# A change to a kernel

A Trainium2 kernel in raw Bass. Each change is traced through the code before it is run; then its result is given, and at the end why.

## The inputs

The reference program's inputs, by name, type and shape:

~~~text
x: float32 [4, 512, 256]
ctx_1024: float32 [4, 512, 256]
g_xattn: float32 [2]
g_ffn: float32 [2]
L0_xattn_W_q: float32 [256, 256]
L0_xattn_W_k: float32 [256, 256]
L0_xattn_W_v: float32 [256, 256]
L0_xattn_W_o: float32 [256, 256]
L0_ffn_scores: float32 [1024, 8]
L0_ffn_expert_weights: float32 [1024, 2]
L0_ffn_expert_indices: int32 [1024, 2]
L0_ffn_w1: float32 [8, 256, 1024]
L0_ffn_w2: float32 [8, 1024, 256]
L0_ffn_bias: float32 [256]
L1_xattn_Wq: float32 [256, 256]
L1_xattn_bq: float32 [256]
L1_xattn_Wk: float32 [256, 256]
L1_xattn_bk: float32 [256]
L1_xattn_Wv: float32 [256, 256]
L1_xattn_bv: float32 [256]
L1_xattn_Wo: float32 [256, 256]
L1_xattn_bo: float32 [256]
L1_ffn_w_gate: float32 [768, 256]
L1_ffn_w_up: float32 [768, 256]
L1_ffn_w_down: float32 [256, 768]
~~~

## The kernel

This version passes the check below. Parts that the changes do not touch are left out, as marked.

~~~python
from contextlib import ExitStack
import numpy as np
import concourse.bass as bass
from concourse import mybir
F32 = mybir.dt.float32
BF16 = mybir.dt.bfloat16
I32 = mybir.dt.int32
U32 = mybir.dt.uint32
ALU = mybir.AluOpType
ACT = mybir.ActivationFunctionType
AX = mybir.AxisListType
P = 128
D = 256
KC = D // P
B, S = 4, 512
NT = B * S // P
TB = S // P
# ... lines 18 to 26 left out
QF = 768
QC = QF // P
BLOCK = 32
# ... lines 30 to 33 left out
MAGIC = 1.5 * 2.0 ** 23
QMAX = 32767.0
TINY = 1e-12
A_MAX, S_X, F_X, S_U, F_U, S_G, F_G, S_2, F_2, S_O, F_O, OUT_F, UNIT, T0, T1 = (0, *range(2, 16))
PIECES = QC * 2
BANKS = QC * B
SIGS = 4
SIG_MAX = 65535.0 / 65536.0
SIG_MAGIC = 1.5 * 2.0 ** 23 / 65536.0
def build_program(nc, io, out):
    with ExitStack() as ctx:
        def sb(name, shape, dt=F32):
            return ctx.enter_context(nc.sbuf_tensor(name, shape, dt))
        def sem(name):
            return ctx.enter_context(nc.semaphore(name))
        PS = ctx.enter_context(nc.psum_tensor("PS", [P, 8, 512], F32))
        BIG = sb("BIG", [P, 32768])
        KSt = sb("KSt", [P, 4 * G * S], BF16)
        Pt = sb("Pt", [P, 4096])
        X = sb("X", [P, NT, D])
        VS = sb("VS", [P, NG, TB, G, DK + 1])
        OT = sb("OT", [P, 2, S])
        TT = sb("TT", [P, 2, D])
        WO = sb("WO", [P, KC, D])
        identf = sb("identf", [P, P])
# ... lines 59 to 62 left out
        tg = sb("tg", [P, 4])
# ... lines 64 to 74 left out
        MR = sb("MR", [PARTS * G, 2, S], BF16)
# ... lines 76 to 80 left out
        magic = sb("magic", [P, 2])
# ... lines 82 to 86 left out
        before = sb("before", [P, ROUTED, E])
# ... lines 88 to 91 left out
        rti = [sb(f"rti{i}", [P, E], I32) for i in range(2)]
        upto = sb("upto", [P, E])
        ex = [sb(f"ex{i}", [1, SLOT_TILES + 1]) for i in range(2)]
        tile_no = sb("tile_no", [P, SLOT_TILES + 1], I32)
        tile_f = sb("tile_f", [P, SLOT_TILES + 1])
        sc = sb("sc", [P, 16])
# ... lines 98 to 103 stand in the diff
        QS = BIG[:, 28672:32768].bitcast(BF16).rearrange("p (g h t) -> p g h t", g=NG, h=G)
        KS = KSt[:, :].rearrange("p (g h t) -> p g h t", g=NG, h=G)
        OALL = BIG[:, 24576:28672].rearrange("p (i n) -> p i n", i=NT)
        at = 0
        CT = BIG[:, at:at + 4096].rearrange("p (c t) -> p c t", c=KC); at += 4096
        XNT = BIG[:, at:at + 1024].rearrange("p (c t) -> p c t", c=KC); at += 1024
        PT = BIG[:, at:at + 3072].bitcast(BF16).rearrange("p (j r t) -> p j r t", j=4, r=PARTS); at += 3072
        VB = BIG[:, at:at + TB * H * (DK + 1)].rearrange("p (t h d) -> p t h d", t=TB, h=H); at += TB * H * (DK + 1)
        RB = BIG[:, at:at + 1024].rearrange("p (j t) -> p j t", j=2); at += 1024
        AW = BIG[:, at:at + 1536].rearrange("p (c n) -> p c n", c=3 * KC); at += 1536
        BV = BIG[:, at:at + D]; at += D
        BQK = BIG[:, at:at + 4]; at += 4
        TGBO = BIG[:, at:at + D]; at += D
        assert at <= E * KC * FF
        assert E * KC * FF <= 24576 - 3 * QC * D
        XN = Pt[:, :].rearrange("p (i n) -> p i n", i=NT)
        XF = BIG[:, 3 * QC * D:3 * QC * D + NT * D].rearrange("p (i n) -> p i n", i=NT)
        PP = Pt[:, :].rearrange("p (q h t) -> p q h t", q=4, h=2)
        qk_dram = nc.dram_tensor("qk_parts", (2, 2, B, NG, PARTS, G * DK, S), BF16).ap()
        v_dram = nc.dram_tensor("v_rows", (2, B, P, TB, H, DK + 1), F32).ap()
        ones_dram = nc.dram_tensor("ones_rows_kept", (PARTS, NG, G, S), BF16).ap()
# ... lines 125 to 138 left out
        dve_link = sem("dve_link")
# ... lines 140 to 179 left out
        gate_int = sem("gate_int")
# ... lines 181 to 203 left out
        qwt_turned = sem("qwt_turned")
        qwt_ready = sem("qwt_ready")
        col_max = sem("col_max")
        max_spread = sem("max_spread")
        nx_ready = sem("nx_ready")
        nx_turned = sem("nx_turned")
# ... lines 210 to 216 stand in the diff
        qw_step = sem("qw_step")
        up_magic = sem("up_magic")
# ... lines 219 to 224 stand in the diff
        prod_done = sem("prod_done")
        dn_done = sem("dn_done")
        y_final = sem("y_final")
        stored = sem("stored")
        block = ctx.enter_context(nc.Block())
        def moe_buffers():
# ... lines 231 to 239 left out
        def quant_buffers():
            return dict(
                raw=BIG[:, 24576 - 3 * QC * D:24576],
                wt=BIG[:, 0:3 * QC * D],
                up=BIG[:, 16896:29184].rearrange("p (c t) -> p c t", c=QC),
                gate=BIG[:, 4608:16896].rearrange("p (c t) -> p c t", c=QC),
                xt=KSt[:, :].bitcast(F32).rearrange("p (c t) -> p c t", c=KC),
                sig=Pt[:, :].rearrange("p (q n) -> p q n", q=SIGS),
            )
        def quant_weight(k):
            w = Q["raw"][:, k * QC * D:(k + 1) * QC * D]
            return w, w.rearrange("p (b n) -> p b n", n=BLOCK), QC * D // BLOCK
        M = moe_buffers()
        Q = quant_buffers()
        def bank(i, k=1):
            return PS[:, i:i + k, :].rearrange("p a b -> p (a b)")
        ST = [bank(0, 2), bank(2, 2)]
        PV = bank(6)
        RING = [bank(4), bank(5), bank(7)]
# ... lines 259 to 269 left out
        def link(eng, ins):
            linked[0] += 1
            ins.then_inc(dve_link, 1)
            eng.wait_ge(dve_link, linked[0])
        def wait(eng, s, value):
            if not isinstance(value, int) or value > 0:
                eng.wait_ge(s, value)
# ... lines 277 to 281 left out
        def over_tiles(eng, body):
            with eng.Fori(0, (SLOT_TILES - 3) // 2) as m:
                for q in range(2):
                    body(m, q, None)
            for t in range(SLOT_TILES - 3, SLOT_TILES):
                body(t // 2, t % 2, t)
        assert SLOT_TILES % 2 == 1
# ... lines 289 to 302 stand in the diff
        FFN_A, FFN_B, FFN_C = range(0, 6), range(6, 12), range(12, NT)
        def x_tiles(some):
            return [x_tile(1, i) for i in some]
        def x_tile(layer, i):
            return TB * ORDER[layer][i // TB] + i % TB
        NORMS = [("first", range(NT)), ("moe", range(ROUTED)), ("rest", range(ROUTED, NT)), ("back0", range(TB)),
# ... lines 309 to 313 left out
        assert B * TB == NT and ROUTED == 2 * TB
# ... lines 315 to 318 left out
        def load_layer(eng, layer):
            eng.dma_start(AW, io["attn_w"][layer, 0:3].rearrange("w (c p) n -> p (w c) n", p=P)).then_inc(aw_in, 16)
            for b in ORDER[layer]:
                eng.dma_start(CT[:, :, b * S:(b + 1) * S],
                              io["ctx_t"][:, b * S:(b + 1) * S].rearrange("(c p) t -> p c t", p=P)).then_inc(ct_in[b], 16)
                if b == ORDER[layer][0]:
# ... lines 325 to 328 left out
        def _(sp):
# ... lines 330 to 429 left out
            for i in range(NT):
                sp.wait_ge(y_final, i + 1)
                sp.dma_start(out[i // TB, (i % TB) * P:(i % TB + 1) * P, :], X[:, i, :]).then_inc(stored, 16)
            sp.wait_ge(stored, 16 * NT)
        @block.gpsimd
        def _(gp):
            gp.memset(identf[:, :], 0.0).then_inc(gp_consts, 1)
# ... lines 437 to 439 left out
            gp.memset(magic[:, 0:1], MAGIC).then_inc(gp_consts, 1)
            gp.memset(magic[:, 1:2], -MAGIC).then_inc(gp_consts, 1)
# ... lines 442 to 449 left out
            gp.tensor_copy(identb[:, :], identf[:, :]).then_inc(consts, 1)
# ... lines 451 to 458 left out
            def prep(layer):
                for n in range(B * layer, B * layer + B):
                    for j in range(4):
                        gp.wait_ge(mid_done, 4 * n + j + 1)
                        gp.tensor_tensor(part_of(j, 2), RB[:, j % 2, :], part_of(j, 1),
                                         ALU.subtract).then_inc(lo_done, 1)
# ... lines 465 to 467 left out
            def split_max(n, g):
# ... lines 469 to 471 left out
                wait(gp, max_turned, s)
                gp.tensor_tensor(MP[:, :, 0, :], MX[:, q, :, :], zero, ALU.subtract).then_inc(max_link, 1)
                gp.wait_ge(max_link, 3 * s + 1)
                gp.tensor_tensor(MD[:, :, :], MX[:, q, :, :], MP[:, :, 0, :], ALU.subtract).then_inc(max_link, 1)
                gp.wait_ge(max_link, 3 * s + 2)
                gp.tensor_tensor(MP[:, :, 1, :], MD[:, :, :], zero, ALU.subtract).then_inc(max_link, 1)
                gp.wait_ge(max_link, 3 * s + 3)
                gp.tensor_tensor(MP[:, :, 2, :], MD[:, :, :], MP[:, :, 1, :], ALU.subtract).then_inc(max_parts, 1)
# ... lines 480 to 490 left out
            def load_experts(n, g, first, last):
# ... lines 492 to 495 left out
                elif g == 1:
                    gp.dma_start(xs_dram.rearrange("(t p) n -> p t n", p=P),
                                 zrow[:, :].unsqueeze(1).to_broadcast([P, SLOT_TILES + 1, D])).then_inc(zeroed, 16)
            assert B == 4 and E == 2 * NG
# ... lines 500 to 514 left out
            for i in range(NT):
                if i == 0:
                    gp.wait_ge(x_upd, NT)
                gp.tensor_tensor(X[:, i, :], X[:, i, :], bias_row[:, :], ALU.add).then_inc(biased, 1)
# ... lines 519 to 525 left out
            def add_bias(n, g, first, last):
                for i in range(TB * g, TB * g + TB) if first else ():
                    gp.tensor_tensor(X[:, i, :], X[:, i, :], bias_row[:, :], ALU.add).then_inc(biased, 1)
            attention(1, add_bias)
            steps = 0
            for k in range(3):
                gp.wait_ge(w_scales, k + 1)
                w, wb, nb = quant_weight(k)
                factor = ws[:, k, 2, 0:nb].unsqueeze(2).to_broadcast([P, nb, BLOCK])
                scale = ws[:, k, 1, 0:nb].unsqueeze(2).to_broadcast([P, nb, BLOCK])
                gp.tensor_tensor(wb, wb, factor, ALU.mult).then_inc(qw_step, 1)
                for first, op0, second, op1 in ((MAGIC, ALU.add, 1.0, ALU.mult),
                                                (MAGIC + 7.0, ALU.min, MAGIC - 8.0, ALU.max),
                                                (-MAGIC, ALU.add, 1.0, ALU.mult)):
                    steps += 1
                    gp.wait_ge(qw_step, steps)
                    gp.tensor_scalar(w, w, first, second, op0, op1).then_inc(qw_step, 1)
# ... lines 543 to 552 stand in the diff
                gp.tensor_scalar(ap, ap, -MAGIC, 1.0, ALU.add, ALU.mult).then_inc(up_int, 1)
        @block.scalar
        def _(act):
            load_layer(act, 0)
            def norm(name):
                act.wait_ge(ln_var, NORM_NO[name] + 1)
                act.activation(sd[:, :], ve[:, :], ACT.Sqrt).then_inc(ln_sd, 1)
            def prep(layer, after):
                act.wait_ge(ab_in, 48 * (layer + 1))
                for n in range(B * layer, B * layer + B):
                    for j in range(4):
                        which, c = 1 - j // 2, j % 2
                        if j == 2:
                            for tc in range(KC):
                                act.wait_ge(tr_done, KC * n + tc + 1)
                                wait(act, qk_done, 4 * n)
                                act.activation(XNT[:, tc, :], bank(tc), ACT.Copy).then_inc(xnt_evac, 1)
                        act.wait_ge(qk_done, 4 * n + j + 1)
                        wait(act, part_out[j], 32 * n)
                        act.activation(part_of(j, 0), bank(2 + j), ACT.Identity,
                                       bias=BQK[:, 2 * which + c:2 * which + c + 1]).then_inc(hi_done, 1)
                    after(n - B * layer)
            def copy_out(s, q):
                act.wait_ge(pv_done, 4 * (s + 1))
                wait(act, ot_turned, s - 1)
                act.activation(OT[:, q, :], PV, ACT.Copy).then_inc(ot_ready, 1)
            def copy_max(n, g, turned):
                act.wait_ge(max_turned, NG * n + g + 1)
                wait(act, max_rows[(g + 2) % NG], 16 * (n + g // 2))
                act.activation(MR[:, g % 2, :], turned[0:PARTS * G, 0:S // 2].bitcast(BF16),
                               ACT.Copy).then_inc(max_copied, 1)
# ... lines 584 to 586 left out
            def attention(layer):
                copy_max(B * layer, 0, TURNED_MAX)
                load_max_rows(B * layer, 0)
                def batch(n, first, last):
                    for g in range(NG):
                        s = NG * n + g
                        for kc in range(TB):
                            u = 4 * s + kc
                            for half in range(2):
                                act.wait_ge(st_done, 2 * u + half + 1)
                                wait(act, pv_done, u - 1)
                                act.activation(PP[:, 2 * (kc % 2) + half, :, :].rearrange("p h t -> p (h t)"),
                                               ST[half], ACT.Exp, scale=DK ** -0.5).then_inc(exp_done, 1)
# ... lines 600 to 610 left out
            def copy_turned(layer, i, source):
                t = NT * layer + i
                act.wait_ge(tro_done, t + 1)
                wait(act, out_done, t - 1)
                act.activation(TT[:, i % 2, :], bank(source)[:, 0:D], ACT.Copy).then_inc(on_evac, 1)
# ... lines 616 to 623 left out
            act.activation(tg[:, :], gates[:, :], ACT.Tanh).then_inc(tg_ready, 1)
# ... lines 625 to 627 left out
            def expert_tile(m, q, t):
# ... lines 629 to 631 left out
                act.activation(M["ys"][:, q, :], bank(4 + q)[:, 0:D], ACT.Copy).then_inc(ys_ready, 1)
# ... lines 633 to 655 left out
            def copy_weight(k, some):
                for a in some:
                    act.wait_ge(qwt_turned, 3 * k + a + 1)
                    act.activation(Q["wt"][:, k * QC * D + a * 512:k * QC * D + a * 512 + 512], bank(4 + a),
                                   ACT.Copy).then_inc(qwt_ready, 1)
# ... lines 661 to 663 left out
            for p in range(B):
                b = ORDER[1][p]
                for c in range(KC):
                    act.wait_ge(nx_turned, KC * p + c + 1)
                    act.activation(Q["xt"][:, c, b * S:(b + 1) * S], bank(p % 2 * 2 + c), ACT.Copy).then_inc(nxt_ready, 1)
            act.wait_ge(scales, 1)
            act.wait_ge(nxt_ready, KC * B)
            for p in range(B):
                b = ORDER[1][p]
                for c in range(KC):
                    ap = Q["xt"][:, c, b * S:(b + 1) * S]
                    act.activation(ap, ap, ACT.Identity, scale=sc[:, F_X:F_X + 1],
                                   bias=magic[:, 0:1]).then_inc(q_magic, 1)
            def copy_banks(some):
                for k in some:
                    act.wait_ge(ug_done, k + 1)
                    act.activation(ug_place(k), bank(k % 4), ACT.Copy).then_inc(ug_copied, 1)
            copy_weight(1, range(3))
            act.activation(table[:, :], magic[:, 0:1], ACT.Sigmoid)
# ... lines 683 to 706 stand in the diff
                ap = piece(Q["gate"], i)
                act.activation(ap, ap, ACT.Identity, scale=sc[:, F_2:F_2 + 1], bias=magic[:, 0:1]).then_inc(gate_scaled, 1)
                scale_up(range(UP_EARLY + i, min(UP_EARLY + i + 1, PIECES)))
            act.wait_ge(scales, 5)
            for i in range(NT):
                act.activation(tokens(i), tokens(i), ACT.Identity, scale=sc[:, F_O:F_O + 1],
                               bias=magic[:, 0:1]).then_inc(o_scaled, 1)
        @block.vector
        def _(dve):
            def route_slots():
# ... lines 717 to 721 left out
                dve.tensor_tensor(slots[:, :, :], hot[:, :, 0, :], hot[:, :, 1, :], ALU.add).then_inc(onehots, 1)
                dve.wait_ge(ranks, 1)
                dve.tensor_copy(totals[:, :, :].rearrange("p i e -> p (i e)"), bank(1)[:, 0:ROUTED * E])
                dve.tensor_copy(place[:, :, :].rearrange("p i e -> p (i e)"),
                                bank(0)[:, 0:ROUTED * E]).then_inc(ranks_taken, 1)
            def route_tiles():
                dve.wait_ge(ranks_taken, 1)
                link(dve, dve.memset(before[:, 0, :], 0.0))
                for i in range(1, ROUTED):
                    link(dve, dve.tensor_tensor(before[:, i, :], before[:, i - 1, :], totals[:, i - 1, :], ALU.add))
                link(dve, dve.tensor_tensor(rt[0][:, :], before[:, ROUTED - 1, :], totals[:, ROUTED - 1, :], ALU.add))
                link(dve, dve.tensor_scalar(rti[0][:, :], rt[0][:, :], float(P - 1), None, ALU.add))
# ... lines 734 to 736 left out
                for e in range(1, E):
                    link(dve, dve.tensor_tensor(upto[:, e:e + 1], upto[:, e - 1:e], rt[1][:, e:e + 1], ALU.add))
            def route_places():
                link(dve, dve.tensor_tensor(rt[2][:, :], upto[:, :], rt[1][:, :], ALU.subtract))
                link(dve, dve.tensor_scalar(rt[3][:, :], rt[2][:, :], float(P), None, ALU.mult))
                link(dve, dve.tensor_tensor(place[:, :, :], place[:, :, :], before[:, :, :], ALU.add))
                link(dve, dve.tensor_tensor(place[:, :, :], place[:, :, :],
                                            rt[3][:, :].unsqueeze(1).to_broadcast([P, ROUTED, E]), ALU.add))
                for k in range(TOPK):
                    link(dve, dve.tensor_tensor(picked[:, :, :], place[:, :, :], hot[:, :, k, :], ALU.mult))
                    link(dve, dve.tensor_reduce(posf[:, k, :], picked[:, :, :], AX.X, ALU.add))
                    if k == 0:
                        link(dve, dve.tensor_tensor(place[:, :, :], place[:, :, :], hot[:, :, 0, :], ALU.add))
# ... lines 750 to 769 left out
            def norm_var(name):
# ... lines 771 to 773 left out
                dve.tensor_scalar(ve[:, :], mv[:, :, 1], EPS, None, ALU.add).then_inc(ln_var, 1)
# ... lines 775 to 781 left out
            def norm_write(tiles, to):
                for i in tiles:
                    dve.tensor_scalar(to[:, i, :], X[:, i, :], mv[:, i, 0:1], rstd[:, i:i + 1],
                                      ALU.subtract, ALU.mult).then_inc(xn_ready, 1)
            def prep(layer, after):
                dve.wait_ge(ab_in, 48 * (layer + 1))
                dve.wait_ge(gp_consts, 8 + layer)
                for n in range(B * layer, B * layer + B):
                    for j in range(4):
                        which, c = 1 - j // 2, j % 2
                        if j == 2:
                            for t2 in range(2):
                                dve.wait_ge(v_done, 2 * n + t2 + 1)
                                wait(dve, v_out, 16 * n)
# ... lines 796 to 802 left out
                        wait(dve, lo_done, 4 * n + j - 1)
                        dve.scalar_tensor_tensor(RB[:, j % 2, :], bank(2 + j),
                                                 BQK[:, 2 * which + c:2 * which + c + 1], part_of(j, 0),
                                                 ALU.add, ALU.subtract).then_inc(r_done, 1)
# ... lines 807 to 809 left out
            def maxima(n, g, some):
                wait(dve, max_parts, NG * n + g - 1)
# ... lines 812 to 815 left out
            def normalise(s, n, g, turned):
# ... lines 817 to 820 left out
                to = BIG[:, bass.ds(24576 + n * (TB * D), TB * D)].rearrange("p (t n) -> p t n", t=TB)
                dve.tensor_tensor(to[:, :, g * G * DK:(g + 1) * G * DK].rearrange("p t (h d) -> p t h d", h=G),
                                  o[:, :, :, 0:DK], rden[:, :, :].unsqueeze(3).to_broadcast([P, TB, G, DK]),
                                  ALU.mult).then_inc(o_ready, 1)
# ... lines 825 to 866 left out
            def update(layer, i, source):
# ... lines 868 to 871 left out
                dve.scalar_tensor_tensor(X[:, tile, :], bank(source)[:, 0:D], tg[:, layer:layer + 1], X[:, tile, :],
                                         ALU.mult, ALU.add).then_inc(x_upd, 1)
# ... lines 874 to 888 left out
            dve.tensor_scalar(bias_row[:, :], bias_row[:, :], tg[:, 2:3], None, ALU.mult).then_inc(tg_bias, 1)
            tail(0)
            def turned(m, q):
                for half in range(2):
                    dve.wait_ge(ht_turned, 2 * (2 * m + q) + half + 1)
                    dve.tensor_copy(M["ht"][:, q, 4 * half:4 * half + 4, :].rearrange("p c n -> p (c n)"),
                                    bank(2 + half)).then_inc(ht_ready, 1)
            def slots_turned(m, q, ahead):
                dve.wait_ge(xs_turned, 2 * m + q + ahead + 1)
                dve.tensor_copy(M["xst"][:, (q + ahead) % 2, :],
                                bank(6 + (q + ahead) % 2)[:, 0:D]).then_inc(xst_ready, 1)
# ... lines 900 to 906 left out
            def combine(i):
                dve.wait_ge(gathered[i], 16 * TOPK)
                y0, y1 = M["got"][:, 0, i, :], M["got"][:, 1, i, :]
                link(dve, dve.tensor_scalar(y0, y0, ew[:, i, 0:1], None, ALU.mult))
                link(dve, dve.scalar_tensor_tensor(y0, y1, ew[:, i, 1:2], y0, ALU.mult, ALU.add))
                dve.scalar_tensor_tensor(X[:, i, :], y0, tg[:, 2:3], X[:, i, :],
                                         ALU.mult, ALU.add).then_inc(combined, 1)
# ... lines 914 to 917 left out
            dve.tensor_scalar(bias_row[:, :], TGBO, tg[:, 1:2], None, ALU.mult).then_inc(tg_bias, 1)
# ... lines 919 to 922 left out
                        dve.wait_ge(combined, TB * p)
                        norm(f"back{p - 1}")
            prep(1, after)
            attention(1)
            def col_abs_max(column, first, count):
# ... lines 928 to 937 stand in the diff
            norm_rstd("ffn_a")
            update_late(8)
            norm_write(x_tiles(FFN_A), XF)
            update_late(9)
            dve.wait_ge(x_upd, NT + 9)
            norm_stats(x_tiles(range(6, 9)), "ffn_b")
# ... lines 944 to 960 left out
            dve.wait_ge(xn_ready, NORM_BASE["ffn_c"])
            col_abs_max(1, 14, 2)
            norm_rstd("ffn_c")
            norm_write(x_tiles(FFN_C), XF)
            col_abs_max(2, 0, TB)
            dve.wait_ge(xn_ready, NORM_BASE["ffn_c"] + len(FFN_C))
            link(dve, col_abs_max(3, TB, TB))
            dve.tensor_reduce(cm[:, 0:1], cmx[:, 0:4], AX.X, ALU.max).then_inc(col_max, 1)
            spread_max(0, 1)
            link(dve, dve.tensor_scalar(sc[:, S_X:S_X + 1], sc[:, A_MAX:A_MAX + 1], 1.0 / QMAX, TINY, ALU.mult, ALU.max))
            dve.reciprocal(sc[:, F_X:F_X + 1], sc[:, S_X:S_X + 1]).then_inc(scales, 1)
            for p in range(B):
                b = ORDER[1][p]
                for c in range(KC):
                    dve.wait_ge(q_magic, KC * p + c + 1)
                    ap = Q["xt"][:, c, b * S:(b + 1) * S]
# ... lines 977 to 1018 stand in the diff
                if i < PIECES:
                    ap = piece(Q["gate"], i)
                    dve.wait_ge(gate_scaled, i + 1)
                    dve.wait_ge(up_int, i + 1)
# ... lines 1023 to 1029 stand in the diff
            dve.tensor_reduce(cm[:, 0:1], cmx[:, 0:PIECES], AX.X, ALU.max).then_inc(col_max, 1)
# ... lines 1031 to 1037 stand in the diff
                    dve.tensor_scalar(tokens(i), tokens(i), MAGIC, None, ALU.subtract).then_inc(o_int, 1)
                if i >= 4:
                    j = i - 4
                    dve.wait_ge(dn_done, j + 1)
                    dve.scalar_tensor_tensor(X[:, j, :], bank(j % 4)[:, 0:D], sc[:, OUT_F:OUT_F + 1], X[:, j, :],
                                             ALU.mult, ALU.add).then_inc(y_final, 1)
        @block.tensor
        def _(pe):
# ... lines 1046 to 1048 left out
            pe.matmul(bank(0)[:, 0:ROUTED * E], upper[:, :], slots[:, :, :].rearrange("p i e -> p (i e)"),
                      start=True, stop=True)
            pe.matmul(bank(1)[:, 0:ROUTED * E], ones[:, :], slots[:, :, :].rearrange("p i e -> p (i e)"),
                      start=True, stop=True).then_inc(ranks, 1)
            def prep(layer):
                pe.wait_ge(aw_in, 16 * (layer + 1))
                for p in range(B):
                    b, n = ORDER[layer][p], B * layer + p
# ... lines 1057 to 1066 left out
            def turn_x(n, b):
                pe.wait_ge(xn_ready, NORM_BASE["rest" if n // B else "first"] + TB * (n % B + 1))
                pe.wait_ge(ranks_taken, 1)
                wait(pe, xnt_evac, KC * n)
                for c in range(KC):
                    for t in range(TB):
                        last = pe.transpose(bank(c)[:, t * P:(t + 1) * P], XN[:, TB * b + t, c * P:(c + 1) * P],
                                            identf[:, :])
                    last.then_inc(tr_done, 1)
            def project(n, b, some):
                for j in some:
                    which, c = 1 - j // 2, j % 2
                    wait(pe, r_done, 4 * (n - 1) + j + 1 if n > 0 else 0)
                    for kc in range(KC):
                        rhs = CT[:, kc, b * S:(b + 1) * S] if which else XNT[:, kc, :]
# ... lines 1082 to 1084 left out
            def project_v(n, b):
                for t in range(TB):
                    wait(pe, v_taken, 2 * (n - 1) + t // 2 + 1 if n > 0 else 0)
# ... lines 1088 to 1093 left out
            def max_scores(n, g, some, max_before=None, out_before=None):
                for i in some:
# ... lines 1096 to 1102 left out
                    else:
                        wait(pe, max_taken, 16 * (NG * n + g) + ring_before(i))
# ... lines 1105 to 1115 left out
            def key_scores(s, n, g, kc, half):
                if kc == 0 and half == 0:
                    pe.wait_ge(max_rows[g], 16 * (n + 1))
                wait(pe, exp_done, 2 * (4 * s + kc) + half - 1)
# ... lines 1120 to 1124 left out
            def values(s, n, g, kc):
                pe.wait_ge(exp_done, 2 * (4 * s + kc) + 2)
                if kc == 0:
                    pe.wait_ge(v_stack[g], 16 * (n + 1))
                    wait(pe, ot_ready, s)
# ... lines 1130 to 1228 left out
            def turn_slots(m, q, ahead):
                p = (q + ahead) % 2
                pe.wait_ge(xs_in[p], 16 * (m + (q + ahead) // 2 + 1))
                wait(pe, xst_ready, 2 * m + q + ahead - 1)
# ... lines 1233 to 1238 left out
            def hidden(m, q, ahead, e):
# ... lines 1240 to 1242 left out
                for half in range(2):
                    wait(pe, gelu_done, 2 * t + half - 1)
# ... lines 1245 to 1249 left out
            def expert_tile(m, q, t):
                n = 2 * m + q
                for half in range(2):
                    pe.wait_ge(gelu_done, 2 * n + half + 1)
                    wait(pe, ht_ready, 2 * n + half - 1)
# ... lines 1255 to 1264 left out
                wait(pe, ys_ready, n - 1)
                for c in range(FC):
                    last = pe.matmul(bank(4 + q)[:, 0:D], M["ht"][:, q, c, :],
# ... lines 1268 to 1288 left out
            def turn_weight(k):
                pe.wait_ge(qw_ready, k + 1)
                wait(pe, qwt_ready, 3 * k)
                chunks = QC if k < 2 else KC
                w = Q["raw"][:, k * QC * D:(k + 1) * QC * D].rearrange("p (c n) -> p c n", c=chunks)
                for a in range(12):
                    ci, co = a // chunks, a % chunks
                    last = pe.transpose(bank(4 + a // 4)[:, (a % 4) * P:(a % 4 + 1) * P],
                                        w[:, co, ci * P:(ci + 1) * P], identf[:, :])
# ... lines 1298 to 1302 left out
            for p in range(B):
                pe.wait_ge(xn_ready, xf_ready[p])
                if p == 1:
                    pe.wait_ge(x_upd, 2 * NT)
                for c in range(KC):
                    wait(pe, nxt_ready, KC * (p - 2) + c + 1 if p > 1 else 0)
                    for t in range(TB):
                        last = pe.transpose(bank(p % 2 * 2 + c)[:, t * P:(t + 1) * P],
                                            XF[:, TB * ORDER[1][p] + t, c * P:(c + 1) * P], identf[:, :])
                    last.then_inc(nx_turned, 1)
# ... lines 1313 to 1319 stand in the diff
            spread_max(0, 1)
            pe.wait_ge(nxt_ready, KC * B)
            wt = Q["wt"]
# ... lines 1323 to 1330 stand in the diff
                    if k < BANKS and c == 0:
                        pe.wait_ge(nx_ready, KC * p + kc + 1)
                    at = w * QC * D + kc * QF + c * P
                    last = pe.matmul(bank(k % 4), wt[:, at:at + P], Q["xt"][:, kc, b * S:(b + 1) * S],
                                     start=(kc == 0), stop=(kc == KC - 1))
                last.then_inc(ug_done, 1)
                if k == BANKS // 2 - 1:
                    turn_weight(2)
                if k == BANKS:
                    spread_max(1, 1)
            spread_max(2, 1, 1)
            spread_max(3, 1)
            spread_max(4, 1)
            pe.wait_ge(qwt_ready, 9)
            for i in range(NT):
                pe.wait_ge(o_int, i + 1)
                if i >= 4:
                    pe.wait_ge(y_final, i - 3)
                for c in range(QC):
                    at = 2 * QC * D + c * D
                    last = pe.matmul(bank(i % 4)[:, 0:D], Q["gate"][:, c, i * P:(i + 1) * P], wt[:, at:at + D],
                                     start=(c == 0), stop=(c == QC - 1))
# ... lines 1353 to 1355 left out
def layout(inputs):
# ... lines 1357 to 1360 left out
    return {
        "x": a["x"],
        "ctx_t": np.ascontiguousarray(a["ctx_1024"].reshape(B * S, D).T),
# ... lines 1364 to 1380 left out
def kernel(**inputs):
# ... lines 1382 to 1387 left out
    out = nc.dram_tensor("out_x", (B, S, D), F32, kind="ExternalOutput").ap()
# ... lines 1389 to 1391 left out
~~~

## The check

Each version is built for the chip and then run in the instruction-level simulator with its race detector on. The run must end, and the outputs must be finite and agree with the reference within bounds. A version can fail by a data race, a semaphore race, a deadlock, NaN or inf, wrong values, a read of memory that it has not written, or a refusal by the build. The simulator fills memory that was never written with NaN and refuses most reads of bytes that still belong to an earlier tile.

## Change 1, to the kernel above

~~~diff
--- before.py
+++ after.py
@@ -98,6 +98,7 @@
         cm = sb("cm", [P, 2])
         cmx = sb("cmx", [P, 64])
         table = sb("table", [P, 1])
+        gcol = sb("gcol", [P, 2])
         ws = sb("ws", [P, 3, 3, QC * D // BLOCK])
         W1 = BIG[:, 0:E * KC * FF]
         W2 = BIG[:, E * KC * FF:2 * E * KC * FF]
@@ -210,7 +211,7 @@
         nxt_ready = sem("nxt_ready")
         ug_done = sem("ug_done")
         ug_copied = sem("ug_copied")
-        ug_max = sem("ug_max")
+        up_copied = sem("up_copied")
         scales = sem("scales")
         q_magic = sem("q_magic")
         w_scales = sem("w_scales")
@@ -219,6 +220,7 @@
         up_int = sem("up_int")
         gate_magic = sem("gate_magic")
         sig_round = sem("sig_round")
+        sig_even = sem("sig_even")
         gate_scaled = sem("gate_scaled")
         o_scaled = sem("o_scaled")
         sig_done = sem("sig_done")
@@ -289,14 +291,19 @@
         def piece(ap, i):
             return ap[:, i // 2, i % 2 * 1024:i % 2 * 1024 + 1024]
         def ug_place(k):
-            k, c = divmod(k, QC)
-            w, p = divmod(k, B)
+            p, c = divmod(k, QC)
             b = ORDER[1][p]
-            return Q["up" if w else "gate"][:, c, b * S:(b + 1) * S]
-        def up_banks(i):
-            return range(BANKS + min(BANKS, i * 5 // 2), BANKS + min(BANKS, (i + 1) * 5 // 2))
-        UP_DONE = -(-BANKS * 2 // 5)
-        UP_EARLY = 6
+            return Q["gate"][:, c, b * S:(b + 1) * S]
+        def gate_piece(i):
+            return piece(Q["gate"], i - 1) if i else gcol[:, 0:1]
+        def sig_piece(i):
+            return Q["sig"][:, i % SIGS, :] if i else gcol[:, 1:2]
+        def up_place(j):
+            p, c = divmod(2 * j, QC)
+            b = ORDER[1][p]
+            return Q["up"][:, c:c + 2, b * S:(b + 1) * S]
+        assert QC % 2 == 0 and PIECES == BANKS // 2
+        UP_EARLY = 3
         def tokens(i):
             return Q["gate"][:, :, i * P:(i + 1) * P]
         ORDER = [[0, 1, 2, 3], [2, 3, 0, 1]]
@@ -543,10 +550,15 @@
                 steps += 1
                 gp.wait_ge(qw_step, steps)
                 gp.tensor_tensor(wb, wb, scale, ALU.mult).then_inc(qw_ready, 1)
-            for i in range(PIECES):
-                ap = piece(Q["gate"], i)
-                gp.wait_ge(gate_magic, i + 1)
-                gp.tensor_scalar(ap, ap, -MAGIC, 1.0, ALU.add, ALU.mult).then_inc(gate_int, 1)
+            for i in range(PIECES + 2):
+                if i <= PIECES:
+                    ap = gate_piece(i)
+                    gp.wait_ge(gate_magic, i + 1)
+                    gp.tensor_scalar(ap, ap, -MAGIC, 1.0, ALU.add, ALU.mult).then_inc(gate_int, 1)
+                if i > 0:
+                    sg = sig_piece(i - 1)
+                    gp.wait_ge(sig_round, i)
+                    gp.tensor_scalar(sg, sg, -SIG_MAGIC, 1.0, ALU.add, ALU.mult).then_inc(sig_even, 1)
             for i in range(PIECES):
                 ap = piece(Q["up"], i)
                 gp.wait_ge(up_magic, i + 1)
@@ -683,24 +695,28 @@
             copy_banks(range(BANKS // 2))
             copy_weight(2, range(3))
             copy_banks(range(BANKS // 2, BANKS))
+            def copy_pair(j):
+                act.wait_ge(ug_done, BANKS + 2 * j + 2)
+                act.activation(up_place(j), PS[:, 2 * (j % 2):2 * (j % 2) + 2, :], ACT.Copy).then_inc(up_copied, 1)
             def scale_up(some):
                 for i in some:
                     ap = piece(Q["up"], i)
                     act.wait_ge(scales, 3)
                     act.activation(ap, ap, ACT.Identity, scale=sc[:, F_U:F_U + 1], bias=magic[:, 0:1]).then_inc(up_magic, 1)
             act.wait_ge(scales, 2)
-            for i in range(PIECES + 1):
-                if i < PIECES:
-                    ap = piece(Q["gate"], i)
+            for i in range(PIECES + 2):
+                if i <= PIECES:
+                    ap = gate_piece(i)
                     act.activation(ap, ap, ACT.Identity, scale=sc[:, F_G:F_G + 1],
                                    bias=magic[:, 0:1]).then_inc(gate_magic, 1)
-                copy_banks(up_banks(i))
                 if i > 0:
-                    j = i - 1
-                    act.wait_ge(gate_int, j + 1)
-                    wait(act, prod_done, j - SIGS + 1)
-                    act.activation(Q["sig"][:, j % SIGS, :], piece(Q["gate"], j), ACT.Sigmoid,
+                    act.wait_ge(gate_int, i)
+                    wait(act, prod_done, i - SIGS)
+                    act.activation(sig_piece(i - 1), gate_piece(i - 1), ACT.Sigmoid,
                                    scale=sc[:, S_G:S_G + 1]).then_inc(sig_done, 1)
+                if 0 < i < PIECES:
+                    copy_pair(i - 1)
+            copy_pair(PIECES - 1)
             scale_up(range(UP_EARLY))
             act.wait_ge(scales, 4)
             for i in range(PIECES):
@@ -928,10 +944,10 @@
                 return dve.tensor_reduce(cmx[:, column:column + 1],
                                          XF[:, first:first + count, :].rearrange("p i n -> p (i n)"), AX.X, ALU.max,
                                          apply_absolute_value=True)
-            def spread_max(r, count):
+            def spread_max(r, count, at=0):
                 dve.wait_ge(max_spread, r + 1)
                 link(dve, dve.tensor_reduce(sc[:, A_MAX:A_MAX + count],
-                                            bank(7)[:, 0:count * P].rearrange("p (k n) -> p k n", k=count),
+                                            bank(7)[:, at * P:(at + count) * P].rearrange("p (k n) -> p k n", k=count),
                                             AX.X, ALU.max))
             def update_late(i):
                 update(1, i, 2 + i % 2)
@@ -977,42 +993,56 @@
                     dve.tensor_scalar(ap, ap, MAGIC, None, ALU.subtract).then_inc(nx_ready, 1)
             def bank_max(k):
                 dve.wait_ge(ug_copied, k + 1)
-                return dve.tensor_reduce(cmx[:, k // BANKS * 32 + k % BANKS:k // BANKS * 32 + k % BANKS + 1], ug_place(k),
+                return dve.tensor_reduce(cmx[:, k:k + 1], ug_place(k),
                                          AX.X, ALU.max, apply_absolute_value=True)
             def next_scale(col, unit, s_, f_):
                 link(dve, dve.tensor_tensor(sc[:, T0:T0 + 1], sc[:, A_MAX + col:A_MAX + col + 1], unit, ALU.mult))
                 link(dve, dve.tensor_scalar(sc[:, s_:s_ + 1], sc[:, T0:T0 + 1], 1.0 / QMAX, TINY, ALU.mult, ALU.max))
                 link(dve, dve.reciprocal(sc[:, T1:T1 + 1], sc[:, s_:s_ + 1]))
                 return dve.tensor_tensor(sc[:, f_:f_ + 1], sc[:, T1:T1 + 1], unit, ALU.mult)
+            def bank_top(k):
+                return dve.tensor_reduce(cmx[:, BANKS + k:BANKS + k + 1], ug_place(k), AX.X, ALU.max)
             for k in range(BANKS):
                 last = bank_max(k)
+                if k < BANKS - 1:
+                    bank_top(k)
             link(dve, last)
             dve.tensor_reduce(cm[:, 0:1], cmx[:, 0:BANKS], AX.X, ALU.max).then_inc(col_max, 1)
+            link(dve, bank_top(BANKS - 1))
+            dve.tensor_reduce(gcol[:, 0:1], cmx[:, BANKS:2 * BANKS], AX.X, ALU.max)
             spread_max(1, 1)
             next_scale(0, sc[:, S_X:S_X + 1], S_G, F_G).then_inc(scales, 1)
+            def pair_max(j):
+                if j < PIECES - 1:
+                    dve.wait_ge(up_copied, j + 1)
+                    src = up_place(j)
+                else:
+                    dve.wait_ge(ug_done, 2 * BANKS)
+                    src = PS[:, 2 * (j % 2):2 * (j % 2) + 2, :]
+                return dve.tensor_reduce(cmx[:, j:j + 1], src, AX.XY, ALU.max, apply_absolute_value=True)
+            def product(i):
+                dve.wait_ge(sig_even, i + 1)
+                if i == 0:
+                    last = dve.tensor_tensor(cmx[:, 32:33], sig_piece(0), gate_piece(0), ALU.mult)
+                else:
+                    last = dve.tensor_tensor_reduce(gate_piece(i), sig_piece(i), gate_piece(i), -1.0, 0.0,
+                                                    ALU.mult, ALU.max, cmx[:, 32 + i:33 + i])
+                return last.then_inc(prod_done, 1)
             for i in range(PIECES + 2):
-                for k in up_banks(i):
-                    last = bank_max(k)
-                if i == UP_DONE:
-                    link(dve, last)
-                    dve.tensor_reduce(cm[:, 1:2], cmx[:, 32:32 + BANKS], AX.X, ALU.max).then_inc(col_max, 1)
-                if i == UP_DONE + 1:
-                    spread_max(2, 1)
-                    next_scale(0, sc[:, S_X:S_X + 1], S_U, F_U).then_inc(scales, 1)
-                if 0 < i <= PIECES:
-                    sg = Q["sig"][:, (i - 1) % SIGS, :]
-                    dve.wait_ge(sig_done, i)
-                    dve.tensor_scalar(sg, sg, SIG_MAX, SIG_MAGIC, ALU.min, ALU.add).then_inc(sig_round, 1)
-                if i > 1:
-                    dve.wait_ge(prod_done, i - 1)
-                    last = dve.tensor_reduce(cmx[:, i - 2:i - 1], piece(Q["gate"], i - 2), AX.X, ALU.max,
-                                             apply_absolute_value=True)
-                if 0 < i <= PIECES:
-                    ap = piece(Q["gate"], i - 1)
-                    dve.wait_ge(sig_round, i)
-                    dve.scalar_tensor_tensor(ap, sg, SIG_MAGIC, ap, ALU.subtract, ALU.mult).then_inc(prod_done, 1)
-            link(dve, last)
-            dve.tensor_reduce(cm[:, 0:1], cmx[:, 0:PIECES], AX.X, ALU.max).then_inc(col_max, 1)
+                if i == PIECES:
+                    link(dve, pair_max(PIECES - 1))
+                    dve.tensor_reduce(cm[:, 1:2], cmx[:, 0:PIECES], AX.X, ALU.max).then_inc(col_max, 1)
+                if i <= PIECES:
+                    dve.wait_ge(sig_done, i + 1)
+                    dve.tensor_scalar(sig_piece(i), sig_piece(i), SIG_MAX, SIG_MAGIC, ALU.min, ALU.add).then_inc(sig_round, 1)
+                if 0 < i < PIECES:
+                    pair_max(i - 1)
+                if i > 0:
+                    product(i - 1)
+            dve.wait_ge(prod_done, PIECES + 1)
+            dve.tensor_reduce(cm[:, 0:1], cmx[:, 32:33 + PIECES], AX.X, ALU.max).then_inc(col_max, 1)
+            spread_max(2, 1, 1)
+            next_scale(0, sc[:, S_X:S_X + 1], S_U, F_U).then_inc(scales, 1)
             spread_max(3, 1)
             next_scale(0, sc[:, S_G:S_G + 1], S_2, F_2).then_inc(scales, 1)
             for i in range(PIECES + 1):
@@ -1023,7 +1053,7 @@
                     dve.scalar_tensor_tensor(ap, ap, MAGIC, piece(Q["up"], i), ALU.subtract,
                                              ALU.mult).then_inc(prod_done, 1)
                 if i > 0:
-                    dve.wait_ge(prod_done, PIECES + i)
+                    dve.wait_ge(prod_done, PIECES + 1 + i)
                     last = dve.tensor_reduce(cmx[:, i - 1:i], piece(Q["gate"], i - 1), AX.X, ALU.max,
                                              apply_absolute_value=True)
             link(dve, last)
@@ -1031,7 +1061,8 @@
             link(dve, dve.tensor_tensor(sc[:, UNIT:UNIT + 1], sc[:, S_2:S_2 + 1], sc[:, S_U:S_U + 1], ALU.mult))
             spread_max(4, 1)
             next_scale(0, sc[:, UNIT:UNIT + 1], S_O, F_O).then_inc(scales, 1)
-            link(dve, dve.tensor_tensor(sc[:, OUT_F:OUT_F + 1], sc[:, S_O:S_O + 1], tg[:, 3:4], ALU.mult))
+            link(dve, dve.scalar_tensor_tensor(sc[:, OUT_F:OUT_F + 1], sc[:, S_O:S_O + 1], -1.0, tg[:, 3:4],
+                                               ALU.mult, ALU.mult))
             for i in range(NT + 4):
                 if i < NT:
                     dve.wait_ge(o_scaled, i + 1)
@@ -1313,7 +1344,7 @@
             def spread_max(r, count, first=0):
                 pe.wait_ge(col_max, r + 1)
                 for k in range(count):
-                    last = pe.matmul(bank(7)[:, k * P:(k + 1) * P], cm[:, first + k:first + k + 1].to_broadcast([P, P]),
+                    last = pe.matmul(bank(7)[:, (first + k) * P:(first + k + 1) * P], cm[:, first + k:first + k + 1].to_broadcast([P, P]),
                                      identf[:, :], start=True, stop=True)
                 last.then_inc(max_spread, 1)
             turn_weight(1)
@@ -1323,8 +1354,10 @@
             for k in range(2 * BANKS):
                 c, p, w = k % QC, k // QC % B, k // BANKS
                 b = ORDER[1][p]
-                if k >= 4:
+                if 4 <= k < BANKS + 4:
                     pe.wait_ge(ug_copied, k - 3)
+                elif k >= 4 and k % 2 == 0:
+                    pe.wait_ge(up_copied, (k - BANKS) // 2 - 1)
                 if k == BANKS:
                     pe.wait_ge(qwt_ready, 6)
                 for kc in range(KC):
~~~

### Trace

1. The hunks in order:
   - `gcol` [P,2] is added.
   - `ug_max` leaves; `up_copied` and `sig_even` arrive.
   - The place helpers are rewritten (`gate_piece`, `sig_piece`, `up_place`), and UP_EARLY goes from 6 to 3.
   - Gpsimd runs 14 trips and also subtracts SIG_MAGIC.
   - Scalar copies up banks in pairs and runs 13 sigmoids.
   - Vector adds `bank_top`, `pair_max` and `product`, and moves the third `spread_max` later, at bank 7 columns 128:256.
   - The later `prod_done` wait moves by one.
   - OUT_F gets the factor -1.0.
   - PE `spread_max` writes columns by `first`, and the ring waits for `up_copied`.

2. Constants: QC = 6, BANKS = 24, PIECES = 12. The helpers give p, c = divmod(k, 6). At j = 0 the pair is k = 24, 25, in banks 0, 1; at j = 5 it is k = 34, 35, in banks 2, 3; at j = 11 it is k = 46, 47, in banks 2, 3. The PE order `c, p = k % QC, k // QC % B` agrees with `up_place`, and both copy operands are [P,2,512].

3. Is `gcol` written before it is read? `dve.tensor_reduce(gcol[:, 0:1], cmx[:, BANKS:2 * BANKS]...)` carries no increment. It precedes `next_scale(...)` and `scales` 2 on the Vector queue, which the Trainium skill calls strict FIFO, and the linked instructions between them separate it from the increment. Its sources, columns 24..47, are the 24 `bank_top` results: 23 precede the linked `last`, and the final one is linked itself. Column 1 is first written by sigmoid 0. This closes.

4. Does `cmx` hold wanted values? `pair_max` writes 0..11 and products write 32..44, out of 64 columns. The earlier readers of 0:24 and 24:48 precede these on the same queue, with links between. The final reduce reads 32:45, which is 13 columns, after `prod_done` 13. This closes.

5. Counts in the gate loop:
   - Scalar i = 0 gives `gate_magic` 1. At i = 1, sigmoid 0 waits `gate_int` 1 and `prod_done` -3, which is skipped.
   - At i = 5, sigmoid 4 waits `prod_done` 1. Slot 0 has had no earlier piece, since piece 0 lives in `gcol`.
   - At i = 9, sigmoid 8 reuses slot 0 and waits `prod_done` 5, which is product 4.
   - At i = 13, sigmoid 12 waits `prod_done` 9, product 8, in the same slot.
   - Gpsimd trip i waits `gate_magic` i+1 and then `sig_round` i. Vector trip i waits `sig_done` i+1, and its product i-1 waits `sig_even` i.

   No trip needs a later one of another engine. The second product loop starts after 13, so `PIECES + 1 + i` is right.

6. Can the PE ring deadlock? k = 24..27 wait `ug_copied` 21..24. k = 28 waits `up_copied` 1, which `copy_pair(0)` gives after `ug_done` 26. k = 46 waits `up_copied` 10, pairs 0..9. Odd k shares the wait of its even partner. At k = 24 `spread_max(1, 1)` waits `col_max` 2, which depends only on the 24 gate copies. No cycle.

7. Are values preserved? The product is -(sig·gate), and its running max starts at 0.0, so it covers the negative side of the SiLU. The positive maximum is at the largest gate value, since SiLU rises for positive inputs, and that value goes through the same rounding in `gcol` into column 32. The sign flip left in `gate` meets the -1.0 in OUT_F. The scale takes a magnitude, so rounding is symmetric. Numerically consistent.

8. Does scaling `up` overtake its maxima? `scale_up` waits `scales` 3, which follows every `pair_max`. UP_EARLY = 3 followed by `range(UP_EARLY + i, ...)` covers pieces 0..11 once. Closed.

9. Are the last pair's two readers ordered? For j = 11 Vector reads PSUM: `dve.wait_ge(ug_done, 2 * BANKS)`, `src = PS[:, 2:4, :]`. Scalar's `copy_pair(PIECES - 1)` waits `ug_done` 24+22+2 = 48 and reads the same banks 2 and 3. Scalar reaches it after sigmoid 12, which needs `gate_int` 13 and `prod_done` 9. Vector reaches its read at trip 12, before `sig_done` 13. Trip 12 does not gate Scalar, and `pair_max` does not wait for `up_copied` 12. Neither read waits for the other. The bytes are only read, so no value depends on the order, but the skill's PSUM page says Scalar and Vector reads of one bank and quadrant at once collide.

10. Are the third and fourth spreads ordered in bank 7? PE `spread_max(2, 1, 1)` writes columns 128:256 after `col_max` 3 and raises `max_spread` to 3. PE then waits only `pe.wait_ge(col_max, r + 1)`, that is 4, and `spread_max(3, 1)` writes bank 7 columns 0:128. Vector raises `col_max` to 4 with `dve.tensor_reduce(cm[:, 0:1], cmx[:, 32:33 + PIECES]...)` and only afterwards runs `spread_max(2, 1, 1)`, which waits `max_spread` 3 and reads bank 7 columns 128:256.

11. Does any line put that read before the PE write? The read's completion goes to `dve_link`, on which PE does not wait, and `scales` 3 is not waited for by PE. In the old code the read of spread 2 came at trip UP_DONE + 1, well before `col_max` 4, so the same wait covered it. Now one increment releases the PE write just as Vector goes on to the read. The columns are disjoint, but both lie in bank 7 on all 128 partitions. The Trainium skill on PSUM says disjoint columns of one bank and quadrant still collide, and that hardware does not stall but raises an error.

12. Other points. `cm` column 0 is rewritten after `max_spread` 2, when PE has read it. `tensor_tensor_reduce` writes SBUF from SBUF operands with one accumulator column; the Trainium skill does not say more of its form. The [P,2] growth is small.

13. Weighing: counts, slots and arithmetic close. Two PSUM pairs have no ordering: Scalar and Vector reads of banks 2 and 3, and the PE write against the Vector read in bank 7. The second is released by one increment and so is likely to coincide on most schedules. The forecast is a PSUM bank conflict; the doubt is whether the check flags accesses at disjoint columns and pairs of reads.

Verdict before the run: it fails with a data race (chance of passing: 42 in 100).

### Result

The version failed with a data race.

~~~text
PsumBankConflict: PSUM bank conflict (core 0): Activation READ(PS) and the earlier DVE READ(PS) both use PSUM bank 2, partitions 0-31, and nothing orders them: the earlier instruction is DVE instruction #1196 and engine Activation is only synchronized with DVE instructions through #1188.
Prior Instruction I-5456 : DVE TensorReduce wait:S[ug_done]>=48 out=[dt.float32@cmx_set+11:[[64, 128], [1, 1]]] in=[dt.float32@PS_set+1024:[[4096, 128], [512, 2], [1, 512]]] op=AluOpType.max axis=AxisListType.XY apply_absolute_value=True  update:S[dve_link]++1
Current Instruction I-3099 : ACT Activation wait:S[ug_done]>=48 out=[dt.float32@BIG_set+25600:[[32768, 128], [2048, 2], [1, 512]]] in=[dt.float32@PS_set+1024:[[4096, 128], [1, 1024]], 0, 1, 0] func=ActivationFunctionType.Copy  update:S[up_copied]++1
~~~

## Trying a fix

Step 9 found it: DVE I-5456 (#1196) is `pair_max(11)`, Activation I-3099 is `copy_pair(11)`; both need only `ug_done` 48, share bank 2, and Activation knows DVE through #1188. Steps 10 and 11 found the same slip in bank 7, mended too.

~~~diff
--- before.py
+++ after.py
@@ -1014,11 +1014,6 @@
             next_scale(0, sc[:, S_X:S_X + 1], S_G, F_G).then_inc(scales, 1)
             def pair_max(j):
-                if j < PIECES - 1:
-                    dve.wait_ge(up_copied, j + 1)
-                    src = up_place(j)
-                else:
-                    dve.wait_ge(ug_done, 2 * BANKS)
-                    src = PS[:, 2 * (j % 2):2 * (j % 2) + 2, :]
-                return dve.tensor_reduce(cmx[:, j:j + 1], src, AX.XY, ALU.max, apply_absolute_value=True)
+                dve.wait_ge(up_copied, j + 1)
+                return dve.tensor_reduce(cmx[:, j:j + 1], up_place(j), AX.XY, ALU.max, apply_absolute_value=True)
             def product(i):
                 dve.wait_ge(sig_even, i + 1)
@@ -1041,6 +1036,6 @@
                     product(i - 1)
             dve.wait_ge(prod_done, PIECES + 1)
+            spread_max(2, 1, 1)
             dve.tensor_reduce(cm[:, 0:1], cmx[:, 32:33 + PIECES], AX.X, ALU.max).then_inc(col_max, 1)
-            spread_max(2, 1, 1)
             next_scale(0, sc[:, S_X:S_X + 1], S_U, F_U).then_inc(scales, 1)
             spread_max(3, 1)
~~~

The last maximum now reads the SBUF copy after `up_copied` 12, so Vector leaves banks 2 and 3 alone. That copy needs `gate_int` 13 and `prod_done` 9, both reachable before Vector trip 12, so no cycle arises. `col_max` 4 now follows the linked read of spread 2, which orders the PE write in bank 7; spread 2 itself needs only `col_max` 3. The remaining risk is a hidden fault in the new product form or its rounding. Chance of passing: 86 in 100.

The patched version passed the check.

The pass confirms that nothing is left for the check to report; the patched version was not run on a chip. The patch cures the fault by ordering Scalar's copy of banks 2 and 3 before Vector's maximum of `up_place(11)` in SBUF. It gives up the direct PSUM read, so trip 12 now waits for that copy. The bank 7 swap was not run alone, so its need rests on the code.

## Why change 1 failed

The deciding rule is in the message and in the Trainium skill's PSUM page: two engines on one bank and quadrant need an order, reads included; the page adds that disjoint columns do not excuse them. Before the change `bank_max(k)` waited `ug_copied` and read `ug_place(k)` in SBUF, so Vector did not read these banks for the `up` maxima.

A chip would be harmed where the reads overlap: the skill reports an error for Scalar read against Vector read, with mostly wrong data. Not run on a chip.

The trace in hindsight. The forecast was right, and step 9 decided it. One sentence of step 5 is false by trip number: "No trip needs a later one of another engine". Vector trip i waits `sig_done` i+1, which Scalar raises in its trip i+1. No cycle follows, because that Scalar trip waits for nothing of Vector later than trip i-2. The result settles one doubt of step 13: the check does flag a pair of reads. It leaves the other, disjoint columns in bank 7, not run, because the check stopped at bank 2. Steps 10 and 11 named that second fault, and the patched version removes it by placing Vector's read before `col_max` 4, so no run shows whether the check would have reported it. Step 13's "likely to coincide on most schedules" was a guess. Step 12 left the form of `tensor_tensor_reduce` open; the message does not concern it, and the patched version passed with that form unchanged.

To carry over. When a change lets a second engine read or write a PSUM bank directly, check that the two engines' accesses to any quadrant of that bank which both use are ordered with each other, reads included, and not merely both after the matmul that filled it.
